# A change to a kernel

A Trainium2 kernel in raw Bass. Each change is traced through the code before it is run; then its result is given, and at the end why.

## The inputs

From the reference program:

~~~python
kernel_name = 'mk_sandwich_d1_jaxref_r4_9a8496'
~~~

The reference program's inputs, by name, type and shape:

~~~text
L0_attn_u: float32 [2, 2048, 256]
L0_attn_in_proj_w: float32 [1024, 256]
L0_attn_out_proj_w: float32 [256, 512]
L0_attn_fwd_conv_w: float32 [512, 1, 4]
L0_attn_fwd_conv_b: float32 [512]
L0_attn_fwd_x_proj_w: float32 [96, 512]
L0_attn_fwd_dt_w: float32 [512, 64]
L0_attn_fwd_dt_b: float32 [512]
L0_attn_fwd_A_log: float32 [512, 16]
L0_attn_fwd_D: float32 [512]
L0_attn_bwd_conv_w: float32 [512, 1, 4]
L0_attn_bwd_conv_b: float32 [512]
L0_attn_bwd_x_proj_w: float32 [96, 512]
L0_attn_bwd_dt_w: float32 [512, 64]
L0_attn_bwd_dt_b: float32 [512]
L0_attn_bwd_A_log: float32 [512, 16]
L0_attn_bwd_D: float32 [512]
L0_ffn_ln1_g: float32 [256]
L0_ffn_ln1_b: float32 [256]
L0_ffn_Wqkv: float32 [256, 768]
L0_ffn_Wproj: float32 [256, 256]
L0_ffn_ln2_g: float32 [256]
L0_ffn_ln2_b: float32 [256]
L0_ffn_Wgate: float32 [256, 8]
L0_ffn_W1: float32 [8, 256, 1024]
L0_ffn_b1: float32 [8, 1024]
L0_ffn_W2: float32 [8, 1024, 256]
L0_ffn_b2: float32 [8, 256]
~~~

## The kernel

This version passes the check below. Parts that the changes do not touch are left out, as marked.

~~~python
from contextlib import ExitStack
import concourse.bass as bass
from concourse import mybir
ACT = mybir.ActivationFunctionType
ALU = mybir.AluOpType
AX_X = mybir.AxisListType.X
F32 = mybir.dt.float32
BF16 = mybir.dt.bfloat16
I32 = mybir.dt.int32
U32 = mybir.dt.uint32
P = 128
B, L, D = 2, 2048, 256
NTOK = B * L
DI = 512
DT = DI // P
NS = 16
TAPS = 4
HALO = TAPS - 1
# ... lines 19 to 24 stand in the diff
KD = D // P
H, HD = 16, 16
E, CAP, FF = 8, 1024, 1024
EPS = 1e-5
# ... lines 29 to 32 left out
class Stage:
# ... lines 34 to 48 left out
    def sb(self, name, shape, dt=F32):
        return self.memory.enter_context(self.nc.sbuf_tensor(f"{self.name}_{name}", shape, dt))
    def ps(self, name, shape, dt=F32):
        return self.memory.enter_context(self.nc.psum_tensor(f"{self.name}_{name}", shape, dt))
    def sems(self, *names):
        made = [self.memory.enter_context(self.nc.semaphore(f"{self.name}_{n}")) for n in names]
        self.used += made
        return made
# ... lines 57 to 60 left out
def make_constants(nc, st):
    k = {
        "ident": st.sb("ident", [P, P]),
# ... lines 64 to 69 left out
        "passed": st.sems("passed")[0],
    }
    with Stage(nc, "const") as s:
        (filled, shaped) = s.sems("filled", "shaped")
        block = s.block()
        @block.gpsimd
        def _(pool):
            pool.memset(k["ident"][:, :], 0.0).then_inc(filled, 1)
# ... lines 78 to 92 left out
def hold(eng, k):
    eng.sem_inc(k["passed"], 1)
def ch_view(ap):
    return ap.rearrange("b (m p) l -> b p m l", p=P)
def tok_view(ap):
    return ap.rearrange("(b c j p) d -> b c p j d", b=B, c=NC, p=P)
def project_inputs(nc, k, u, in_wT, xin, sz, exp_in):
    with Stage(nc, "proj") as s:
# ... lines 101 to 112 left out
        turn = [s.ps(f"turn{i}", [P, C]) for i in range(KD)]
        mmx = [s.ps(f"mmx{i}", [P, C]) for i in range(2)]
        mmz = [s.ps(f"mmz{i}", [P, C]) for i in range(2)]
        loaded_x = s.pool_dma_sems("loaded_x0", "loaded_x1")
        stored_x = s.sems("stored_x0", "stored_x1")
        stored_z = s.sems("stored_z0", "stored_z1")
        (loaded_w, stats_done, mv_done, log_done, rstd_done, xn_done, turned, h_act, h_dve,
         x_mm, z_mm, x_out, z_out, zeroed, pads, clears) = s.sems(
# ... lines 121 to 123 left out
        xview, xinv, szv = tok_view(u), ch_view(xin), tok_view(sz)
        block = s.block()
        @block.sync
        def _(sp):
            sp.dma_start(w[:, :, :], in_wT.rearrange("(k p) m -> p k m", p=P)).then_inc(loaded_w, 16)
            sp.wait_ge(zeroed, 2)
            for b in range(B):
                sp.dma_start(xinv[b, :, :, 0:HALO], zeros[:, :, :]).then_inc(pads, 16)
                sp.dma_start(xinv[b, :, :, HALO + L:], zeros[:, :, :]).then_inc(pads, 16)
# ... lines 133 to 147 left out
        def _(pool):
            pool.memset(zeros[:, :, :], 0.0).then_inc(zeroed, 1)
            pool.memset(cleared[:, :], 0.0).then_inc(zeroed, 1)
            with pool.Fori(0, B) as b:
                for c in range(NC):
# ... lines 153 to 155 left out
                    pool.dma_start(xt[c % 2][:, :, :], xview[b, c]).then_inc(loaded_x[c % 2], 16)
            pool.wait_ge(xn_done, B * NC + 1)
            pool.dma_start(xt[0][:, :, :], xview[0, 0]).then_inc(loaded_x[0], 16)
        @block.vector
        def _(dve):
# ... lines 161 to 164 left out
            def normalize(i, n, nth):
                x = xt[i]
                dve.wait_ge(loaded_x[i], nth * 16 + 16)
# ... lines 168 to 181 left out
            def copy_turned(i, n):
# ... lines 183 to 185 left out
                dve.tensor_copy(hT[i][:, 1, :], turn[1][:, :]).then_inc(h_dve, 1)
# ... lines 187 to 199 left out
        def _(act):
# ... lines 201 to 203 left out
            def serve_ln(n):
                act.preload_act_table_set(EXP_AND_LN)
                act.wait_ge(mv_done, n + 1)
                act.activation(rstd[:, :], mv[:, :, 1], ACT.Ln, bias=k["eps"][:, :]).then_inc(log_done, 1)
                act.wait_ge(log_done, n + 1)
                act.activation(rstd[:, :], rstd[:, :], ACT.Exp, scale=-0.5).then_inc(rstd_done, 1)
            def copy_turned(i, n):
# ... lines 211 to 213 left out
                act.activation(hT[i][:, 0, :], turn[0][:, :], ACT.Copy).then_inc(h_act, 1)
# ... lines 215 to 227 left out
        def _(pe):
# ... lines 229 to 242 left out
            with pe.Fori(0, B) as b:
                for c in range(NC):
# ... lines 245 to 247 left out
                    for m in range(DT):
# ... lines 249 to 255 left out
                        pe.wait_ge(z_out, t * DT + m + 1 + 2 * DT - 2)
                        for q in range(KD):
                            last = pe.matmul(mmz[m % 2][:, :], h[:, q, m * P:(m + 1) * P], w[:, q, DI:],
                                             start=q == 0, stop=q == KD - 1)
# ... lines 260 to 269 stand in the diff
        an = s.sb("an", [P, 2, DT, NS])
        wp = s.sb("wp", [P, 2, DT, PROJ])
        wrk = s.sb("wrk", [RANK, 2, DI])
        xc = [s.sb(f"xc{i}", [P, DT, C]) for i in range(2)]
        dt = [s.sb(f"dt{i}", [P, DT, C]) for i in range(2)]
        dtx = s.sb("dtx", [P, DT, C])
        dtxT = [s.sb(f"dtxT{i}", [P, JT, DI]) for i in range(2)]
        ee = s.sb("ee", [P, DT, C])
# ... lines 278 to 284 stand in the diff
        hC = [s.sb(f"hC{i}", [P, DT, C]) for i in range(2)]
        state = s.sb("state", [P, 2, NS, DT])
        acc = s.ps("acc", [P, JT, DI])
# ... lines 288 to 293 stand in the diff
            "loaded_w", "diags", "a_raw", "a_ready", "fr_mm", "fr_out", "silu_ok", "e_ok", "u_ok", "v_ok", "d_ok",
            "ln_ok", "dt_ok", "front_ok", "stored_c", "bd_ok", "bx_mm", "da_ok", "h_ok", "hc_ok", "saved", "zeroed",
            "acc_ok", "skip_ok", "y_out", "y_stored")
# ... lines 297 to 310 stand in the diff
                back += 1
            return j - back + 1 + HELD_H
        def all_units(eng, body):
            with eng.Fori(0, B) as b:
                for c in range(NC):
                    for d in range(2):
                        body(b, c, d, (b * NC + c) * 2 + d)
        @block.sync
        def _(sp):
# ... lines 320 to 348 stand in the diff
                pool.memset(hC[i][:, :, :], 0.0).then_inc(hc_ok, HELD_HC // 2)
# ... lines 350 to 355 stand in the diff
                pool.wait_ge(saved, b * (2 * NC * NS) + HELD_SAVED)
                hold(pool, k)
                pool.memset(state[:, :, :, :], 0.0).then_inc(zeroed, 1)
                for c in range(NC):
                    for d in range(2):
                        f = (b * NC + c) * 2 + d
                        for n in range(NS):
                            q = f * NS + n
                            h, rows = hh[n % 2], cbc[n // GROUP % 2][:, n % GROUP, :]
                            edge = C - 1 if d == 0 else 0
                            if n % GROUP == 0:
                                pool.wait_ge(loaded_c[n // GROUP % 2], f * 32 + (n // GROUP // 2) * 16 + 16)
                            for half in range(2):
                                ms = slice(2 * half, 2 * half + 2)
                                pool.wait_ge(h_ok, q * DT + 2 * half + 2 + HELD_H)
                                if half:
                                    hold(pool, k)
                                    pool.tensor_copy(state[:, d, n, :], h[:, :, edge]).then_inc(saved, 1)
                                pool.wait_ge(acc_ok, q * DT + 2 * half + 2)
# ... lines 375 to 381 stand in the diff
            def conv_out(d, f, m, group):
                if m == 0 and not (isinstance(f, int) and f < 2):
                    act.wait_ge(skip_ok, f - 1)
                    act.wait_ge(front_ok, f - 1)
                act.wait_ge(fr_mm, group + 1)
                act.activation(xc[d][:, m, :], fr[:, :], ACT.Identity, bias=cb[:, d, m:m + 1]).then_inc(fr_out, 1)
            def silu(d, f, group):
                act.wait_ge(fr_out, group + 1)
                act.activation(xc[d][:, :, :], xc[d][:, :, :], ACT.Silu).then_inc(silu_ok, 1)
                act.preload_act_table_set(EXP_AND_LN)
            def proj_out(f, group):
                if not (isinstance(f, int) and f == 0):
                    act.wait_ge(stored_c, f * 16)
                act.wait_ge(fr_mm, group + 1)
                act.activation(pr[:, :], fr[0:PROJ, :], ACT.Copy).then_inc(fr_out, 1)
            def bt_out(d, group):
                act.wait_ge(fr_mm, group + 1)
                act.activation(bt[d][:, :, :], fr[:, 0:JT * 2 * NS].rearrange("p (j n) -> p j n", j=JT), ACT.Copy
                               ).then_inc(fr_out, 1)
            def dt_out(d, f, m, group):
# ... lines 402 to 409 stand in the diff
            def front_one_plus(f):
                act.wait_ge(e_ok, f + 1)
                act.wait_ge(y_stored, f * 16 + 16)
                act.activation(uu[:, :, :], ee[:, :, :], ACT.Identity, bias=k["one"][:, :]).then_inc(u_ok, 1)
# ... lines 414 to 429 stand in the diff
                js = slice(2 * half, 2 * half + 2)
                if half == 0:
                    act.wait_ge(acc_ok, f * SUB + LAG)
                    act.wait_ge(d_ok, f + 1)
                act.activation(uu[:, js, :], acc[:, js, :], ACT.Copy).then_inc(y_out, 1)
# ... lines 435 to 439 left out
            for m in range(DT):
                conv_out(0, 0, m, m)
            silu(0, 0, 3)
            proj_out(0, 4)
            bt_out(0, 5)
            for m in range(DT):
                dt_out(0, 0, m, 6 + m)
# ... lines 447 to 454 stand in the diff
            act.wait_ge(dt_ok, 1)
            for m in range(DT):
                decay(0, 0, 0, m)
            act.wait_ge(fr_out, 14)
            spread_b(0, 0)
            def unit(b, c, d, f):
                o, g, first = 1 - d, f + 1, f * FR_ALL + FR_BEGIN
                def middle(n):
                    if n == 2:
                        for half in range(2):
                            evacuate(f, half)
                    if n == 3:
# ... lines 467 to 482 stand in the diff
                    if n == 0:
                        silu(o, g, first - 1)
                    if n == 3:
# ... lines 486 to 513 stand in the diff
                        act.wait_ge(dt_ok, g + 1)
                    for m in range(DT):
                        decay(dn, q + 1, at, m)
                    tail(n)
# ... lines 518 to 521 left out
            act.wait_ge(y_stored, 16 * (UNITS + 2))
        @block.vector
        def _(dve):
            dve.wait_ge(loaded_w, 16 * NW)
# ... lines 526 to 535 stand in the diff
            dve.tensor_scalar(an[:, :, :, :], an[:, :, :, :], -1.0, None, ALU.mult).then_inc(a_ready, 1)
            def softplus_low(d, f):
                dve.wait_ge(u_ok, f + 1)
                dve.wait_ge(v_ok, f + 1)
                dve.scalar_tensor_tensor(out=ee[:, :, :], in0=uu[:, :, :], scalar=-1.0, in1=dt[d][:, :, :],
                                         op0=ALU.add, op1=ALU.subtract).then_inc(d_ok, 1)
            def softplus(d, f):
                dve.wait_ge(ln_ok, f + 1)
                dve.wait_ge(d_ok, f + 1)
                dve.scalar_tensor_tensor(out=dt[d][:, :, :], in0=dtx[:, :, :], scalar=0.0, in1=ee[:, :, :],
                                         op0=ALU.max, op1=ALU.subtract).then_inc(dt_ok, 1)
# ... lines 547 to 555 stand in the diff
                dve.wait_ge(bx_mm, f * SUB + j + 1 + HELD_BX)
                dve.wait_ge(da_ok, f * SUB + j + 1)
                if m == 0:
                    dve.wait_ge(saved, q + 1)
                if m % 2 == 0:
                    dve.wait_ge(hc_ok, q * 2 + m // 2 + HELD_HC - 3)
                r = slice(None) if d == 0 else slice(None, None, -1)
                dve.tensor_tensor_scan(hh[n % 2][:, m, r], dA[n % 2][:, m, r], bx[bank(j)][:, r],
# ... lines 564 to 578 stand in the diff
        def _(pe):
# ... lines 580 to 597 stand in the diff
                        pe.wait_ge(silu_ok, f + 1)
                        pe.wait_ge(fr_out, group)
                    last = pe.matmul(fr[0:PROJ, :], wp[:, d, m, :], xc[d][:, m, :], start=m == 0, stop=m == DT - 1)
                    if m == DT - 1:
                        last.then_inc(fr_mm, 1)
            def turn_bc(group):
                pe.wait_ge(fr_out, group)
                hold(pe, k)
                for j in range(JT):
# ... lines 607 to 614 stand in the diff
                if j == 0:
                    pe.wait_ge(front_ok, f + 1)
                pe.wait_ge(fr_out, group)
                for m in range(DT):
# ... lines 619 to 640 stand in the diff
                n, m = a // DT, a % DT
                pe.wait_ge(hc_ok, f * (2 * NS) + 2 * n + m // 2 + 1 + HELD_HC)
                if a == 0:
                    pe.wait_ge(y_out, f * 2 + 2)
                for j in range(JT):
                    last = pe.matmul(acc[:, j, m * P:(m + 1) * P], hC[n % 2][:, m, j * P:(j + 1) * P],
                                     k["ident"][:, :], start=a == 0, stop=False, is_transpose=True,
                                     skip_group_check=True)
                last.then_inc(acc_ok, 1)
            def skip(d, j):
                for m in range(DT):
                    last = pe.matmul(acc[:, j, m * P:(m + 1) * P], xc[d][:, m, j * P:(j + 1) * P],
                                     ddiag[:, d, m, :], start=False, stop=False, skip_group_check=True)
                if j == JT - 1:
                    last.then_inc(skip_ok, 1)
            FIRST = 11
            adds = {j: [j - LAG] for j in range(SUB) if not LAG <= j < 2 * FIRST - LAG}
            for j in range(FIRST, 2 * FIRST - LAG):
# ... lines 659 to 688 stand in the diff
                add(UNITS, a)
def scan_layouts(i):
    import numpy as np
    def both(name, lay):
        return np.ascontiguousarray(np.stack([lay(np.asarray(i[f"{d}_{name}"])) for d in ("fwd", "bwd")], 1))
    def vec(a):
# ... lines 695 to 702 stand in the diff
        "dtb": both("dt_b", vec),
        "alog": both("A_log", lambda a: rows(a.T)),
        "dskip": both("D", vec),
    }
def mix_and_qkv(nc, k, y, sz, u, out_wT, g1, b1, wqkv, rope, x1, xf, qk, va):
    with Stage(nc, "mix") as s:
        yf = [s.sb(f"yf{i}", [P, JT, DI]) for i in range(2)]
        yb = [s.sb(f"yb{i}", [P, JT, DI]) for i in range(2)]
        z = [s.sb(f"z{i}", [P, JT, DI]) for i in range(2)]
        ut = [s.sb(f"ut{i}", [P, JT, D]) for i in range(2)]
        tab = s.sb("tab", [P, 2, NC, JT, 2, HD // 2])
        gated = s.sb("gated", [P, JT, DI])
# ... lines 715 to 732 left out
        turn = [s.ps(f"turn{i}", [P, C]) for i in range(2)]
# ... lines 734 to 737 left out
        loaded = s.sems("loaded0", "loaded1")
        stored_v = s.pool_dma_sems("stored_v0", "stored_v1")
        stored_h = s.sems(*[f"stored_h{i}" for i in range(H // 4)])
        (loaded_w, summed, gated_ok, g_turned, g_out, o_mm, st_ok, mv_ok, log_ok, rstd_ok, n_ok, x1_ok, h_ok,
         h_turned, h_out, qk_mm, v_mm, rc_ok, rot_ok, hi_ok, rest_ok, mid_ok, lo_ok, spread, v_out, hd_turned,
         hd_out, ones_ok, x1_read) = s.sems(
# ... lines 744 to 776 left out
        def _(pool):
# ... lines 778 to 782 left out
            def gate(i, n):
                pool.wait_ge(summed, n + 1)
                pool.wait_ge(g_turned, n * DT)
                pool.tensor_tensor(gated[:, :, :], yf[i][:, :, :], z[i][:, :, :], ALU.mult).then_inc(gated_ok, 1)
# ... lines 787 to 822 left out
        def _(dve):
# ... lines 824 to 841 left out
            def add_up(i, n, nth):
                dve.wait_ge(loaded[i], nth * 64 + 64)
                dve.tensor_tensor(yf[i][:, :, :], yf[i][:, :, :], yb[i][:, :, :], ALU.add).then_inc(summed, 1)
# ... lines 845 to 847 left out
            def make_x1(i, n):
                dve.wait_ge(stored_x1, n * 16)
                normalize(x1t, po, 0, n * 3)
                dve.tensor_tensor(x1t[:, :, :], x1t[:, :, :], ut[i][:, :, :], ALU.add).then_inc(x1_ok, 1)
# ... lines 852 to 877 left out
            def chunk(b, c, t):
                i, nth = c % 2, b * HB + c // 2
                for j in range(JT):
# ... lines 881 to 895 left out
                    dve.wait_ge(hd_turned, t * H)
# ... lines 897 to 907 left out
        def _(act):
# ... lines 909 to 911 left out
            def store_heads(b, c, t, g):
                act.wait_ge(hd_out, t * H + 4 * g + 5)
# ... lines 914 to 917 left out
            def gated_copy(n, m):
                act.wait_ge(g_turned, n * DT + m + 1)
                act.wait_ge(o_mm, n)
                act.activation(gT[:, m, :], turn[m % 2][:, :], ACT.Copy).then_inc(g_out, 1)
            def rstd_of(which, n):
                act.wait_ge(mv_ok, n * 3 + which + 1)
                act.activation(rstd[:, which, :], mv[:, which, :, 1], ACT.Ln, bias=k["eps"][:, :]).then_inc(log_ok, 1)
                act.wait_ge(log_ok, n * 3 + which + 1)
                act.activation(rstd[:, which, :], rstd[:, which, :], ACT.Exp, scale=-0.5).then_inc(rstd_ok, 1)
            def h_copies(n):
                act.wait_ge(v_mm, n * JT)
                for m in range(KD):
                    act.wait_ge(h_turned, n * KD + m + 1)
                    act.activation(hT[:, m, :], turn[m % 2][:, :], ACT.Copy).then_inc(h_out, 1)
            def spread_parts(j, q):
# ... lines 933 to 939 left out
                act.activation(pt[:, 1, :, 4, :], pt[:, 1, :, 3, :], ACT.Copy).then_inc(spread, 1)
# ... lines 941 to 945 left out
            def chunk(b, c, t):
# ... lines 947 to 960 left out
                for h in range(H):
                    g = h // 4
                    act.wait_ge(hd_turned, t * H + h + 1)
                    if h % 4 == 0:
                        act.wait_ge(stored_h[g], t * 32)
                    act.activation(heads[g][:, h % 4, :, :], ph[h % 2][:, :, :], ACT.Copy).then_inc(hd_out, 1)
# ... lines 967 to 976 left out
        def _(pe):
# ... lines 978 to 1008 left out
            def chunk(b, c, t):
# ... lines 1010 to 1029 left out
                for h in range(H):
                    pe.wait_ge(hd_out, t * H + h)
# ... lines 1032 to 1051 left out
def attend(nc, k, qk, va, pick_heads, attnT):
    KT = L // P
    QUAD = C // P
# ... lines 1055 to 1063 left out
    first = [units[shares[st]:shares[st + 1]] for st in range(N2)]
# ... lines 1065 to 1070 left out
    SETS = 4
    with Stage(nc, "attend") as s:
# ... lines 1073 to 1077 left out
        diag = [s.sb(f"diag{i}", [P, QUAD, C]) for i in range(2)]
        pick = s.sb("pick", [P, 2, 64])
# ... lines 1080 to 1093 left out
        loaded = s.sems(*[f"loaded{i}" for i in range(SETS)])
        (loaded_v, loaded_pick, mx_ok, ones_ok, filled, v_ok, s1_mm, s1_read, m_ok, hi_ok, mr_ok, mid_ok, lo_ok, m_turned,
         m_rows, m_in, s2_mm, s2_read, pv_ok, pv_out, added, lden_ok, rden_ok, out_ok) = s.sems(
# ... lines 1097 to 1103 left out
        def prob_buffer(st):
            qc, quad, _ = second[st]
            if quad == qc:
                return diag[qc % 2]
            return full[(qc * (qc - 1) // 2 + quad) % 2]
        def quads_back(st):
            own = prob_buffer(st)
            back = 1
            while prob_buffer((st - 2 * back) % N2) is not own:
                back += 1
            return back
# ... lines 1115 to 1121 stand in the diff
        @block.sync
        def _(sp):
            sp.dma_start(pick[:, :, :], pick_heads).then_inc(loaded_pick, 16)
            sp.dma_start(vall[:, :, :], vav).then_inc(loaded_v, 16)
# ... lines 1126 to 1129 left out
            def head(b, hp, i, n, nth, j, turn):
                load((qk[b, hp * 2 + i, 0], qk[b, hp * 2 + i, 1]), j, n)
            heads(sp, head)
            for j in range(2):
                load((qk[0, j, 0], qk[0, j, 1]), j, B * H + j)
        @block.gpsimd
        def _(pool):
# ... lines 1137 to 1139 left out
            for i in range(2):
                pool.memset(diag[i][:, :, :], 0.0).then_inc(filled, 1)
# ... lines 1142 to 1149 left out
            pool.wait_ge(stored, 16 * B * H // 2)
        @block.vector
        def _(dve):
# ... lines 1153 to 1165 left out
            def split_max(n1):
# ... lines 1167 to 1171 left out
                dve.tensor_scalar(mparts[:, 0, :], m[:, :], -1.0, None, ALU.mult).then_inc(hi_ok, 1)
# ... lines 1173 to 1188 left out
            def normalize(nth, qc):
# ... lines 1190 to 1192 left out
                dve.tensor_tensor(out[:, qc, :], px[0:32, :], rden[:, :], ALU.mult).then_inc(out_ok, 1)
# ... lines 1194 to 1210 left out
        def _(act):
# ... lines 1212 to 1221 left out
            def evacuate(i, n, nth, qc):
                act.wait_ge(pv_ok, (n + 1) * NQ + (ends[qc] + 1) // 2)
                act.wait_ge(added, nth * NC)
                act.activation(sums[i][:, qc, :], pv[:, :], ACT.Copy).then_inc(pv_out, 1)
# ... lines 1226 to 1232 left out
            def head(b, hp, i, n, nth, j, turn):
                for st, (qc, quad, half) in enumerate(second):
# ... lines 1235 to 1237 left out
                    act.wait_ge(s2_mm, (n + SETS - 1) * N2 + st + 1)
# ... lines 1239 to 1255 left out
            act.wait_ge(m_in, (B * H + 2) * 48)
        @block.tensor
        def _(pe):
            pe.sem_inc(s2_mm, (SETS - 1) * N2)
# ... lines 1260 to 1312 left out
            def add(nth, qc):
# ... lines 1314 to 1346 left out
def head_picks():
    import numpy as np
    pick = np.zeros((4, 32, 2, 64), np.float32)
# ... lines 1350 to 1354 left out
def route(nc, k, attnT, xf, wproj, g2, b2, wgate, expert_iota, x3, exp_in, slots, gates):
    with Stage(nc, "route") as s:
        at = [s.sb(f"at{i}", [P, KD, C]) for i in range(2)]
# ... lines 1358 to 1388 left out
        turn = [s.ps(f"turn{i}", [P, C]) for i in range(KD)]
        pg = s.ps("pg", [P, JT, E])
        pc = s.ps("pc", [P, JT + 1, E])
        loaded = s.sems("loaded0", "loaded1")
        sent = s.pool_dma_sems(*[f"sent{i}" for i in range(NC)])
        (stored_x3,) = s.sems("stored_x3")
        (loaded_w, tri0, tri_ok, base_ok, o_mm, x3_ok, st_ok, mv_ok, log_ok, rstd_ok, n_ok, h_ok,
         h_turned, h_out_a, h_out_d, g_mm, max_ok, sub_ok, ex_ok, sum_ok, rec_ok, gt_ok, top_ok, topi_ok,
         chosen_ok, hot_ok, mask_ok, c_mm, rank_ok, prod_ok, place_ok, over_ok, based, slot_ok, send_ok) = s.sems(
# ... lines 1398 to 1411 left out
        def _(sp):
# ... lines 1413 to 1417 left out
            def load(b, c, t, i, nth, nth_n):
                sp.wait_ge(x3_ok, t + 1)
                sp.dma_start(at[i][:, :, :], atv[b, :, :, c * C:(c + 1) * C]).then_inc(loaded[i], 16)
# ... lines 1421 to 1443 left out
        def _(dve):
# ... lines 1445 to 1447 left out
            def make_x3(i, n):
                dve.wait_ge(o_mm, n + 1)
                dve.wait_ge(stored_x3, n * 16)
                dve.tensor_tensor(x3t[:, :, :], po[:, :, :], xt[i][:, :, :], ALU.add).then_inc(x3_ok, 1)
# ... lines 1452 to 1612 left out
def run_experts(nc, k, exp_in, w1, b1, w2, b2, exp_out):
    ST = CAP // P
    CH = CAP // C
    FT = FF // P
    with Stage(nc, "experts") as s:
# ... lines 1618 to 1625 left out
        turn = [s.ps(f"turn{i}", [P, C]) for i in range(KD * CH)]
        ph = [s.ps(f"ph{i}", [P, C]) for i in range(2)]
        py = [s.ps(f"py{i}", [P, D]) for i in range(2)]
# ... lines 1629 to 1718 left out
def combine(nc, k, exp_out, slots, gates, x3, x1, out):
    with Stage(nc, "combine") as s:
        idx = k["offsets"]
        gt = [s.sb(f"gt{i}", [P, JT, 2]) for i in range(2)]
        rows = [s.sb(f"rows{i}", [P, JT, 2, D]) for i in range(2)]
# ... lines 1724 to 1813 left out
def sandwich_block(nc, a, out):
    def scratch(name, shape, dt=F32):
        return nc.dram_tensor(f"scratch_{name}", shape, dt, kind="Internal").ap()
    xin = scratch("xin", (B, DI, L + 2 * HALO))
    sz = scratch("sz", (NTOK, DI))
    y = scratch("y", (2 * B * NC + 1, P, JT, DI))
    crows = scratch("crows", (2, NS, C))
# ... lines 1821 to 1870 left out
~~~

## The check

Each version is built for the chip and then run in the instruction-level simulator with its race detector on. The run must end, and the outputs must be finite and agree with the reference within bounds. A version can fail by a data race, a semaphore race, a deadlock, NaN or inf, wrong values, a read of memory that it has not written, or a refusal by the build. The simulator fills memory that was never written with NaN and refuses most reads of bytes that still belong to an earlier tile. The race detector takes semaphore waits and drains, with what follows from them, as order. Queue order serves between TensorE's matmuls and transposes, except in the row-tile case below; on another engine it does not order a compute instruction's write after an earlier compute instruction's read, whatever the distance. It also counts as data races, when nothing orders them, two engines on one PSUM bank and 32-partition quadrant, reads included; two matmuls from different row tiles of one tiling mode into one bank and quadrant; and two Pool instructions in which different Q7 cores both read or both write the same 16 partitions, the cores being counted from each operand's start partition. A wait on an engine's compute instruction covers its earlier compute instructions. Most reads of SBUF or PSUM bytes last written under another tensor's name are refused, padding included.

## Change 1, to the kernel above

~~~diff
--- before.py
+++ after.py
@@ -19,6 +19,8 @@
 RANK = 64
 PROJ = RANK + 2 * NS
 GROUP = 4
+STRIP = P // TAPS
+COLS = P // STRIP
 C = 512
 NC = L // C
 JT = C // P
@@ -260,10 +262,11 @@
                         last.then_inc(z_mm, 1)
 def scan_channels(nc, k, xin, crows, y, convw, convb, xpw, dtw, dtb, alog, dskip):
     with Stage(nc, "scan") as s:
-        xw = [s.sb(f"xw{i}", [P, DT, C + HALO]) for i in range(2)]
-        diag = s.sb("diag", [P, 2, DT, TAPS, P])
+        xs = [s.sb(f"xs{i}", [P, COLS, C]) for i in range(2)]
+        pick = s.sb("pick", [P, STRIP])
+        taps = s.sb("taps", [P, 2, DT, COLS, STRIP])
         ddiag = s.sb("ddiag", [P, 2, DT, P])
-        cw = s.sb("cw", [P, 2, DT, TAPS])
+        cw = s.sb("cw", [P, 2, DT, COLS])
         cb = s.sb("cb", [P, 2, DT])
         db = s.sb("db", [P, 2, DT])
         dk = s.sb("dk", [P, 2, DT])
@@ -278,7 +281,7 @@
         uu = s.sb("uu", [P, DT, C])
         pr = s.sb("pr", [PROJ, C])
         bt = [s.sb(f"bt{i}", [P, JT, 2 * NS]) for i in range(2)]
-        dBxT = [s.sb(f"dBxT{i}", [P, JT, DI]) for i in range(2)]
+        dBxT = [s.sb(f"dBxT{i}", [P, JT, DI]) for i in range(3)]
         cbc = [s.sb(f"cbc{i}", [P, GROUP, C]) for i in range(2)]
         dA = [s.sb(f"dA{i}", [P, DT, C]) for i in range(2)]
         hh = [s.sb(f"hh{i}", [P, DT, C]) for i in range(2)]
@@ -288,6 +291,7 @@
         bx = [s.ps(f"bx{i}", [P, C]) for i in range(3)]
         fr = s.ps("fr", [P, C])
         loaded_x = s.sems("loaded_x0", "loaded_x1")
+        (picked, relu_ok) = s.sems("picked", "relu_ok")
         loaded_c = s.sems("loaded_c0", "loaded_c1")
         (loaded_w, diags, a_raw, a_ready, fr_mm, fr_out, silu_ok, e_ok, u_ok, v_ok, d_ok, ln_ok, dt_ok, front_ok,
          stored_c, bd_ok, bx_mm, da_ok, h_ok, hc_ok, saved, zeroed, acc_ok, skip_ok, y_out, y_stored) = s.sems(
@@ -297,14 +301,22 @@
         NW = 7
         SUB = NS * DT
         UNITS = B * NC * 2
-        xinv = ch_view(xin)
+        xinv = xin.rearrange("b (m g r) l -> b m r g l", g=COLS, r=STRIP)
         block = s.block()
         FR_PROJ, FR_BT, FR_DT, FR_NEXT, FR_TURN, FR_LAST, FR_ALL = 0, 1, 2, 6, 9, 13, 14
         FR_BEGIN = 18
         HELD_HC, HELD_H, HELD_SAVED, HELD_BX = 16, 8, 2, 8
         LAG = 8
+        AT_DT, AT_NEXT, AT_TURN, AT_LAST, AT_SKIP = (18, 21, 24, 27), (30, 36, 41), (49, 51, 53, 55), 58, (14, 16, 19, 22)
         def bank(j):
             return 1 if j == SUB - 1 else j % 3
+        def turned_slot(n):
+            return 1 if n == NS - 1 else n % 3
+        def turned_free(n):
+            back = 1
+            while turned_slot((n - back) % NS) != turned_slot(n):
+                back += 1
+            return (n - back + 1) * DT + HELD_BX
         def bank_free(j):
             back = 1
             while bank((j - back) % SUB) != bank(j):
@@ -320,29 +332,51 @@
             for dst, src in ((cw[:, :, :, :], convw), (cb[:, :, :], convb), (db[:, :, :], dtb), (dk[:, :, :], dskip),
                              (an[:, :, :, :], alog), (wp[:, :, :, :], xpw), (wrk[:, :, :], dtw)):
                 sp.dma_start(dst, src).then_inc(loaded_w, 16)
-            def load_x(b, c, d):
+            def load_x(b, c, d, m):
                 at = c * C if d == 0 else (NC - 1 - c) * C + HALO
-                sp.dma_start(xw[d][:, :, :], xinv[b, :, :, at:at + C + HALO]).then_inc(loaded_x[d], 16)
-            for d in range(2):
-                load_x(0, 0, d)
+                for tap in range(TAPS):
+                    o = at + tap
+                    sp.dma_start(xs[m % 2][tap * STRIP:(tap + 1) * STRIP, :, :], xinv[b, m, :, :, o:o + C]
+                                 ).then_inc(loaded_x[m % 2], 16)
+            def store_c(f, d):
+                sp.wait_ge(fr_out, f * FR_ALL + 5)
+                sp.dma_start(crows[d], pr[RANK:RANK + NS, :]).then_inc(stored_c, 16)
+            def load_c(f, d, g):
+                sp.wait_ge(hc_ok, (f * NS + g * GROUP - 2 * GROUP) * 2 + 2 * GROUP + HELD_HC)
+                sp.dma_start(cbc[g % 2][:, :, :],
+                             crows[d:d + 1, g * GROUP:(g + 1) * GROUP, :].broadcast_to([P, GROUP, C])
+                             ).then_inc(loaded_c[g % 2], 16)
+            for m in range(2):
+                load_x(0, 0, 0, m)
+            for m in range(2, DT):
+                sp.wait_ge(fr_mm, m - 1)
+                load_x(0, 0, 0, m)
+            for m in range(2):
+                sp.wait_ge(fr_mm, m + 3)
+                load_x(0, 0, 1, m)
+            for m in range(2, DT):
+                sp.wait_ge(fr_mm, 14 + m - 1)
+                load_x(0, 0, 1, m)
             with sp.Fori(0, B) as b:
                 for c in range(NC):
                     for d in range(2):
                         f = (b * NC + c) * 2 + d
-                        sp.wait_ge(fr_mm, f * FR_ALL + 4)
+                        first = f * FR_ALL + FR_BEGIN
+                        nb, nc_ = (b, c + 1) if c + 1 < NC else (1 - b, 0)
+                        store_c(f, d)
+                        sp.wait_ge(stored_c, f * 16 + 16)
+                        for g in range(2):
+                            load_c(f, d, g)
+                        sp.wait_ge(fr_mm, first)
                         hold(sp, k)
-                        if c + 1 < NC:
-                            load_x(b, c + 1, d)
-                        else:
-                            load_x(1 - b, 0, d)
-                        sp.wait_ge(fr_out, f * FR_ALL + 5)
-                        sp.dma_start(crows[d], pr[RANK:RANK + NS, :]).then_inc(stored_c, 16)
-                        sp.wait_ge(stored_c, f * 16 + 16)
-                        for g in range(NS // GROUP):
-                            sp.wait_ge(hc_ok, (f * NS + g * GROUP - 2 * GROUP) * 2 + 2 * GROUP + HELD_HC)
-                            sp.dma_start(cbc[g % 2][:, :, :],
-                                         crows[d:d + 1, g * GROUP:(g + 1) * GROUP, :].broadcast_to([P, GROUP, C])
-                                         ).then_inc(loaded_c[g % 2], 16)
+                        for m in range(2):
+                            load_x(nb, nc_, d, m)
+                        for g in range(2, 4):
+                            load_c(f, d, g)
+                        for m in range(2, DT):
+                            sp.wait_ge(fr_mm, first + FR_NEXT + m - 1)
+                            hold(sp, k)
+                            load_x(nb, nc_, d, m)
         @block.gpsimd
         def _(pool):
             for i in range(2):
@@ -350,6 +384,7 @@
             pool.sem_inc(saved, HELD_SAVED)
             def front_relu_and_e(d, g):
                 pool.wait_ge(e_ok, g + 1)
+                pool.wait_ge(relu_ok, (g + 1) * DT)
                 pool.tensor_tensor(dt[d][:, :, :], dt[d][:, :, :], ee[:, :, :], ALU.add).then_inc(v_ok, 1)
             front_relu_and_e(0, 0)
             with pool.Fori(0, B) as b:
@@ -375,7 +410,7 @@
                                 pool.tensor_tensor(hC[n % 2][:, ms, :], h[:, ms, :],
                                                    rows.unsqueeze(1).broadcast_to([P, 2, C]), ALU.mult
                                                    ).then_inc(hc_ok, 1)
-                            if n == 7:
+                            if n == 6:
                                 front_relu_and_e(1 - d, f + 1)
         @block.scalar
         def _(act):
@@ -402,8 +437,7 @@
                 if m == 0 and not (isinstance(f, int) and f == 0):
                     act.wait_ge(dt_ok, f)
                 act.wait_ge(fr_mm, group + 1)
-                act.activation(ee[:, m, :], fr[:, :], ACT.Abs, bias=db[:, d, m:m + 1])
-                act.activation(dt[d][:, m, :], fr[:, :], ACT.Relu, bias=db[:, d, m:m + 1]).then_inc(fr_out, 1)
+                act.activation(ee[:, m, :], fr[:, :], ACT.Abs, bias=db[:, d, m:m + 1]).then_inc(fr_out, 1)
             def front_exp(f, group):
                 act.wait_ge(fr_out, group + 1)
                 act.activation(ee[:, :, :], ee[:, :, :], ACT.Exp, scale=-1.0).then_inc(e_ok, 1)
@@ -414,16 +448,13 @@
             def front_log(f):
                 act.wait_ge(u_ok, f + 1)
                 act.activation(dtx[:, :, :], uu[:, :, :], ACT.Ln).then_inc(ln_ok, 1)
-            def turned_out(d, f, j, group):
-                act.wait_ge(fr_mm, group + 1)
-                act.activation(dtxT[d][:, j, :], fr[:, :], ACT.Copy).then_inc(fr_out, 1)
             def decay(d, q, n, m):
                 act.wait_ge(h_ok, q * DT + m + 1)
                 act.activation(dA[n % 2][:, m, :], dt[d][:, m, :], ACT.Exp, scale=an[:, d, m, n:n + 1]
                                ).then_inc(da_ok, 1)
             def spread_b(d, n):
                 for j in range(JT):
-                    last = act.activation(dBxT[n % 2][:, j, :], dtxT[d][:, j, :], ACT.Copy,
+                    last = act.activation(dBxT[turned_slot(n)][:, j, :], dtxT[d][:, j, :], ACT.Copy,
                                           scale=bt[d][:, j, NS + n:NS + n + 1])
                 last.then_inc(bd_ok, 1)
             def evacuate(f, half):
@@ -447,8 +478,6 @@
             front_exp(0, 9)
             front_one_plus(0)
             front_log(0)
-            for j in range(JT):
-                turned_out(0, 0, j, 10 + j)
             for m in range(DT):
                 conv_out(1, 1, m, 14 + m)
             act.wait_ge(a_ready, 1)
@@ -467,16 +496,16 @@
                         proj_out(g, first + FR_PROJ)
                     if n == 4:
                         bt_out(o, first + FR_BT)
-                    if n == 6:
-                        dt_out(o, g, 2, first + FR_DT + 2)
+                    if n in (5, 6):
+                        dt_out(o, g, n - 4, first + FR_DT + n - 4)
+                    if n == 7:
+                        front_exp(g, first + FR_DT + 3)
                     if n == 8:
-                        conv_out(d, f + 2, 0, first + FR_NEXT)
-                    if n == 10:
-                        conv_out(d, f + 2, 1, first + FR_NEXT + 1)
-                    if n == 13:
-                        turned_out(o, g, 1, first + FR_TURN + 1)
-                    if n == 14:
-                        turned_out(o, g, 3, first + FR_TURN + 3)
+                        front_one_plus(g)
+                    if n == 9:
+                        front_log(g)
+                    if n == 11:
+                        conv_out(d, f + 2, 2, first + FR_NEXT + 2)
                     if n == 15:
                         conv_out(d, f + 2, 3, first + FR_LAST)
                 def tail(n):
@@ -486,28 +515,16 @@
                         store(f)
                     if n == 4:
                         dt_out(o, g, 0, first + FR_DT)
-                    if n == 5:
-                        dt_out(o, g, 1, first + FR_DT + 1)
                     if n == 6:
                         dt_out(o, g, 3, first + FR_DT + 3)
-                    if n == 7:
-                        front_exp(g, first + FR_DT + 3)
-                    if n == 8:
-                        front_one_plus(g)
-                    if n == 9:
-                        front_log(g)
-                    if n == 11:
-                        conv_out(d, f + 2, 2, first + FR_NEXT + 2)
-                    if n == 12:
-                        turned_out(o, g, 0, first + FR_TURN)
-                    if n == 13:
-                        turned_out(o, g, 2, first + FR_TURN + 2)
+                    if n in (8, 9):
+                        conv_out(d, f + 2, n - 8, first + FR_NEXT + n - 8)
                 for n in range(NS):
                     q = f * NS + n
                     dn, at = (d, n + 1) if n + 1 < NS else (o, 0)
                     if n + 1 == NS:
                         act.wait_ge(fr_out, first + FR_TURN + JT)
-                    act.wait_ge(bx_mm, q * DT + HELD_BX)
+                    act.wait_ge(bx_mm, f * SUB + turned_free(n + 1 if n + 1 < NS else NS))
                     spread_b(dn, at)
                     middle(n)
                     if n + 1 == NS:
@@ -526,10 +543,15 @@
             dve.sem_inc(y_stored, 16)
             dve.sem_inc(h_ok, HELD_H)
             dve.tensor_scalar(an[:, :, :, :], an[:, :, :, :], 80.0, None, ALU.min).then_inc(a_raw, 1)
+            for t in range(TAPS):
+                rows = slice(t * STRIP, (t + 1) * STRIP)
+                last = dve.tensor_copy(pick[rows, :], k["ident"][rows, rows])
+            last.then_inc(picked, 1)
+            dve.wait_ge(picked, 1)
             for d in range(2):
                 for m in range(DT):
-                    for j in range(TAPS):
-                        dve.tensor_scalar(diag[:, d, m, j, :], k["ident"][:, :], cw[:, d, m, j:j + 1], None, ALU.mult)
+                    for g in range(COLS):
+                        dve.tensor_scalar(taps[:, d, m, g, :], pick[:, :], cw[:, d, m, g:g + 1], None, ALU.mult)
                     dve.tensor_scalar(ddiag[:, d, m, :], k["ident"][:, :], dk[:, d, m:m + 1], None, ALU.mult)
             dve.memset(acc[:, :, :], 0.0).then_inc(diags, 1)
             dve.wait_ge(a_raw, 2)
@@ -547,9 +569,22 @@
             def times_x(d, f):
                 dve.wait_ge(dt_ok, f + 1)
                 dve.tensor_tensor(dtx[:, :, :], dt[d][:, :, :], xc[d][:, :, :], ALU.mult).then_inc(front_ok, 1)
+            def relu(d, f, m, group):
+                if m == 0 and not (isinstance(f, int) and f == 0):
+                    dve.wait_ge(dt_ok, f)
+                dve.wait_ge(fr_mm, group + 1)
+                dve.tensor_scalar(dt[d][:, m, :], fr[:, :], db[:, d, m:m + 1], 0.0, ALU.add, ALU.max
+                                  ).then_inc(relu_ok, 1)
+            def turned_out(d, j, group):
+                dve.wait_ge(fr_mm, group + 1)
+                dve.tensor_copy(dtxT[d][:, j, :], fr[:, :]).then_inc(fr_out, 1)
+            for m in range(DT):
+                relu(0, 0, m, 6 + m)
             softplus_low(0, 0)
             softplus(0, 0)
             times_x(0, 0)
+            for j in range(JT):
+                turned_out(0, j, 10 + j)
             def scan(d, f, n, m):
                 j = n * DT + m
                 q = f * NS + n
@@ -564,15 +599,23 @@
                                        state[:, d, n, m:m + 1], ALU.mult, ALU.add).then_inc(h_ok, 1)
             def unit(b, c, d, f):
                 o, g = 1 - d, f + 1
+                first = f * FR_ALL + FR_BEGIN
                 dve.wait_ge(zeroed, b + 1)
                 for n in range(NS):
                     for m in range(DT):
                         scan(d, f, n, m)
+                        at = n * DT + m
+                        if at in AT_DT:
+                            i = AT_DT.index(at)
+                            relu(o, g, i, first + FR_DT + i)
+                        if at in AT_TURN:
+                            i = AT_TURN.index(at)
+                            turned_out(o, i, first + FR_TURN + i)
+                    if n == 8:
+                        softplus_low(o, g)
                     if n == 9:
-                        softplus_low(o, g)
+                        softplus(o, g)
                     if n == 10:
-                        softplus(o, g)
-                    if n == 11:
                         times_x(o, g)
             all_units(dve, unit)
         @block.tensor
@@ -580,18 +623,16 @@
             pe.wait_ge(loaded_w, 16 * NW)
             pe.sem_inc(bx_mm, HELD_BX)
             pe.wait_ge(diags, 1)
-            def conv(d, group, nth, m, taps):
-                for j in taps:
-                    if j == 0:
-                        if m == 0:
-                            pe.wait_ge(loaded_x[d], nth * 16 + 16)
-                        if not (isinstance(group, int) and group == 0):
-                            pe.wait_ge(fr_out, group)
-                    o = j if d == 0 else HALO - j
-                    last = pe.matmul(fr[:, :], diag[:, d, m, j, :], xw[d][:, m, o:o + C], start=j == 0,
-                                     stop=j == TAPS - 1)
-                    if j == TAPS - 1:
-                        last.then_inc(fr_mm, 1)
+            def conv(d, group, u, m):
+                pe.wait_ge(loaded_x[m % 2], (u * 2 + m // 2 + 1) * 16 * TAPS)
+                if not (isinstance(group, int) and group == 0):
+                    pe.wait_ge(fr_out, group)
+                if m == 0 and not (isinstance(u, int) and u == 0):
+                    pe.wait_ge(relu_ok, (u - 1) * DT + DT if not isinstance(u, int) else DT)
+                for g in range(COLS):
+                    last = pe.matmul(fr[g * STRIP:(g + 1) * STRIP, :], taps[:, d, m, g, :], xs[m % 2][:, g, :],
+                                     start=True, stop=True, skip_group_check=True)
+                last.then_inc(fr_mm, 1)
             def proj(d, f, group, steps):
                 for m in steps:
                     if m == 0:
@@ -607,8 +648,10 @@
                     last = pe.transpose(fr[:, j * 2 * NS:(j + 1) * 2 * NS], pr[RANK:PROJ, j * P:(j + 1) * P],
                                         k["ident"][RANK:PROJ, RANK:PROJ])
                 last.then_inc(fr_mm, 1)
-            def dt_of(d, m, group):
+            def dt_of(d, f, m, group):
                 pe.wait_ge(fr_out, group)
+                if m:
+                    pe.wait_ge(relu_ok, f * DT + m)
                 pe.matmul(fr[:, :], wrk[:, d, m * P:(m + 1) * P], pr[0:RANK, :], start=True, stop=True
                           ).then_inc(fr_mm, 1)
             def turn_dtx(f, j, group):
@@ -619,22 +662,22 @@
                     last = pe.transpose(fr[:, m * P:(m + 1) * P], dtx[:, m, j * P:(j + 1) * P], k["ident"][:, :])
                 last.then_inc(fr_mm, 1)
             for m in range(DT):
-                conv(0, m, 0, m, range(TAPS))
+                conv(0, m, 0, m)
             proj(0, 0, 4, range(DT))
             turn_bc(5)
             for m in range(DT):
-                dt_of(0, m, 6 + m)
+                dt_of(0, 0, m, 6 + m)
             for j in range(JT):
                 turn_dtx(0, j, 10 + j)
             for m in range(DT):
-                conv(1, 14 + m, 0, m, range(TAPS))
+                conv(1, 14 + m, 1, m)
             def inject(d, f, j):
                 n, m = j // DT, j % DT
                 if m == 0:
                     pe.wait_ge(bd_ok, f * NS + n + 1)
                 pe.wait_ge(h_ok, f * SUB + bank_free(j))
                 for t in range(JT):
-                    last = pe.transpose(bx[bank(j)][:, t * P:(t + 1) * P], dBxT[n % 2][:, t, m * P:(m + 1) * P],
+                    last = pe.transpose(bx[bank(j)][:, t * P:(t + 1) * P], dBxT[turned_slot(n)][:, t, m * P:(m + 1) * P],
                                         k["ident"][:, :])
                 last.then_inc(bx_mm, 1)
             def add(f, a):
@@ -659,30 +702,27 @@
                 adds[j] = [2 * (j - FIRST), 2 * (j - FIRST) + 1]
             def unit(b, c, d, f):
                 o, g, first = 1 - d, f + 1, f * FR_ALL + FR_BEGIN
-                nth = b * NC + c + 1
                 for j in range(SUB):
                     if 7 <= j < 11:
                         proj(o, g, first + FR_PROJ, [j - 7])
                     if j == 15:
                         turn_bc(first + FR_BT)
-                    if j in (18, 22, 25, 27):
-                        m = (18, 22, 25, 27).index(j)
-                        dt_of(o, m, first + FR_DT + m)
-                    if 30 <= j < 34:
-                        conv(d, first + FR_NEXT, nth, 0, [j - 30])
-                    if 36 <= j < 40:
-                        conv(d, first + FR_NEXT + 1, nth, 1, [j - 36])
-                    if 42 <= j < 46:
-                        conv(d, first + FR_NEXT + 2, nth, 2, [j - 42])
-                    if j in (49, 51, 53, 55):
-                        turn_dtx(g, (j - 49) // 2, first + FR_TURN + (j - 49) // 2)
-                    if 57 <= j < 61:
-                        conv(d, first + FR_LAST, nth, 3, [j - 57])
+                    if j in AT_DT:
+                        m = AT_DT.index(j)
+                        dt_of(o, g, m, first + FR_DT + m)
+                    if j in AT_NEXT:
+                        m = AT_NEXT.index(j)
+                        conv(d, first + FR_NEXT + m, f + 2, m)
+                    if j in AT_TURN:
+                        t = AT_TURN.index(j)
+                        turn_dtx(g, t, first + FR_TURN + t)
+                    if j == AT_LAST:
+                        conv(d, first + FR_LAST, f + 2, 3)
                     inject(d, f, j)
                     for a in adds.get(j, []):
                         add(f, a)
-                    if j in (14, 16, 20, 23):
-                        skip(d, (14, 16, 20, 23).index(j))
+                    if j in AT_SKIP:
+                        skip(d, AT_SKIP.index(j))
             pe.wait_ge(hc_ok, HELD_HC)
             all_units(pe, unit)
             for a in range(-LAG, 0):
@@ -695,8 +735,10 @@
         return a.reshape(DT, P).T
     def rows(a):
         return a.T.reshape(DT, P, -1).transpose(1, 0, 2)
+    def taps(d):
+        return np.asarray(i[f"{d}_conv_w"])[:, 0, :].reshape(DT, COLS, STRIP, TAPS).transpose(3, 2, 0, 1)
     return {
-        "convw": both("conv_w", lambda a: rows(a[:, 0, :].T)),
+        "convw": np.ascontiguousarray(np.stack([taps("fwd"), taps("bwd")[::-1]], 2).reshape(P, 2, DT, COLS)),
         "convb": both("conv_b", vec),
         "xpw": both("x_proj_w", lambda a: rows(np.concatenate([a[:RANK], a[RANK + NS:], a[RANK:RANK + NS]]))),
         "dtw": both("dt_w", lambda a: a.T),
@@ -1115,7 +1157,7 @@
         block = s.block()
         def heads(eng, body):
             with eng.Fori(0, B) as b:
-                with eng.Fori(0, H // SETS) as turn:
+                for turn in range(H // SETS):
                     for j in range(SETS):
                         hp = turn * (SETS // 2) + j // 2
                         body(b, hp, j % 2, b * H + turn * SETS + j, b * (H // 2) + hp, j, b * (H // SETS) + turn)
~~~

### Trace

1. Hunks in diff order.
 - Constants: STRIP = 32, COLS = 4.
 - Scan buffers: `xw` becomes `xs` [P,4,512] ×2, `diag` becomes `pick` [P,32] and `taps` [P,2,4,4,32], and `cw` ends in COLS.
 - `dBxT` goes from 2 to 3 buffers.
 - New semaphores `picked` and `relu_ok`.
 - `xinv` view, AT_* tuples, `turned_slot`, `turned_free`.
 - SP: four strip loads per m, with `store_c` and `load_c` reordered.
 - Pool: waits `relu_ok`; `front_relu_and_e` moves from n = 7 to n = 6.
 - ACT: the Relu leaves `dt_out`, `turned_out` leaves ACT, `spread_b` takes three slots, and middle/tail are rescheduled.
 - DVE: builds `pick` and `taps`, gains `relu` and `turned_out` reading PSUM `fr`, and softplus runs one n earlier.
 - PE: strip `conv`, extra `relu_ok` waits, new positions.
 - `scan_layouts`: convw layout.
 - `attend`: `turn` becomes a Python loop.

2. Space. `xw` held 2·8240 = 16480 B and `xs` holds 16384. `diag` held 16384; `taps` is 4096 and `pick` 128. The third `dBxT` adds 8192. The net is a reduction of 4064 B, so no overflow arises here.

3. Is the convolution still the same sum? Partition tap·32+r of `xs[m%2][:, g, :]` holds channel m·128+g·32+r at offset at+tap. `pick` stacks four 32×32 identities, because `k["ident"][rows, rows]` is a diagonal block. `cw` at that partition is conv_w[channel, tap], from `.transpose(3, 2, 0, 1)`. So the matmul for g sums four taps into fr partitions 32g..32g+31. For d = 1 the old code used weight j at offset 3−j, and `taps("bwd")[::-1]` gives the same pairing. Values agree.

4. Are the four matmuls legal in one bank? Each has K = 128, so one row tile, and column tiles 0/32/64/96. The Trainium skill's PSUM page says different column tiles may access one bank at once on disjoint partitions; only row tiles may not. Each `start=True` clears bits in its own quadrant. Closed.

5. Is `xs` overwritten while being read?
 - Prologue: unit 0, m = 2 waits `fr_mm` ≥ 1 (conv 0 done). Unit 1, m = 0 waits ≥ 3 (conv 2 done). Unit 1, m = 2 waits ≥ 15 (group 14 done).
 - Main, f = 0: m = 0,1 wait ≥ 18 (group 17, the last conv of unit 1). m = 2 waits 18+6+1 = 25 (group 24, conv m = 0 of unit 2). m = 3 waits 26.
 - Counts: u = 2, m = 0 waits (4+0+1)·64 = 320. Before it, units 0 and 1 put 4·64 on that parity, and this load brings 320. Each earlier set was waited to its full count. Closed.

6. Can SP's new order block PE? `load_c(f, d, 3)` waits `hc_ok` f·32+32, which is Pool through n = 7. That Pool step needs add 23, which PE issues at j = 31. Convs at j = 30 and 36 use m = 0,1, loaded before `load_c` 2 and 3. The m = 2 conv is at j = 41. No cycle.

7. `dBxT` slots: n = 6 uses slot 0, last used by n = 3; the wait is (6−3+1)·4+8 = 24, exactly injects through n = 3. n = 15 uses slot 1 after n = 13, so 14·4+8 = 64. At the unit's end, `turned_free(NS)` evaluates `turned_slot(16)` = 1, although the real slot is 0. With back = 1 it gives 72, so all 64 injects of the unit must end. This is stricter than needed. PE reaches j = 63 without ACT's last `conv_out`, since no `fr` group follows 58 within that unit, and dA for n = 15 was already produced. No cycle.

8. `fr_out` now counts from two engines. `turned_out` on DVE and the others on ACT each wait `fr_mm` ≥ group+1, and PE opens the next group only after `fr_out` ≥ group. Increments therefore alternate through PE, so a threshold names one group. Closed.

9. The new reader of `fr`: who else touches the bank in the dt groups? ACT does
 `act.wait_ge(fr_mm, group + 1)` then `act.activation(ee[:, m, :], fr[:, :], ACT.Abs, ...).then_inc(fr_out, 1)`.
 DVE does `dve.wait_ge(fr_mm, group + 1)` then `dve.tensor_scalar(dt[d][:, m, :], fr[:, :], ..., ALU.add, ALU.max).then_inc(relu_ok, 1)`.
 In the prologue, m = 0, group 6: both wait `fr_mm` ≥ 7 and both become ready on the same matmul's completion. Both read all 128 partitions of the one bank `fr`.

10. Is there an order between these two reads through another semaphore? `relu` does not wait `fr_out`, and its only other wait is `dt_ok`, skipped for f = 0 and shared with ACT otherwise. `dt_out` does not wait `relu_ok`. The `relu_ok` waits sit on Pool (`(g + 1) * DT`) and on PE (`dt_of`, `conv` at m = 0). `dt_of` for m+1 waits both `fr_out` and `relu_ok`, which joins the two readers afterwards and protects the matmul's write, but does not separate Abs from relu. In the main loop, f = 0, m = 1, group 21: ACT in `middle(5)` and DVE after scan 21 have the same two waits and again no edge.

11. Does read against read matter? The PSUM page of the Trainium skill says any two engines on one bank and quadrant at once collide, ScalarE read with VectorE read included. The check counts it as a data race, reads included. Before the change Abs and Relu were both on ACT, so this pair did not exist.

12. Remaining places. The order relu → Pool add is kept by `relu_ok` ≥ (g+1)·4. Conv at m = 0 for u = f+2 waits (f+1)·4+4, all relus of unit f+1. For the dt schedule, relu 0 follows scan 18 and `dt_of` 1 sits at j = 21; ACT's `dt_out` 0 comes in tail(4), after decay for n = 5, so scans up to 23 have their dA. `pick` is waited on by `picked` before `taps` reads it, and `diags` is attached to a later DVE instruction, which covers the earlier ones. The `attend` loop only turns `turn` into integers; left-out lines there cannot be checked.

13. Weighing. Arithmetic, slots, loads and progress hold on the printed lines. The one fault is the unordered ACT Abs and DVE relu on bank `fr`, present from the first dt group of the scan prologue and independent of schedule, since no semaphore path joins them. The forecast is a data race report of the PSUM bank kind.

Verdict before the run: it fails with a data race (chance of passing: 4 in 100).

### Result

The version failed with a data race.

~~~text
PsumBankConflict: PSUM bank conflict (core 0): Activation READ(scan_fr) and the earlier DVE READ(scan_fr) both use PSUM bank 7, partitions 0-31, and nothing orders them: the earlier instruction is DVE instruction #197 and engine Activation is only synchronized with DVE instructions through #195.
Prior Instruction I-9107 : DVE TensorScalarPtr wait:S[scan_fr_mm]>=7 out=[dt.float32@scan_dt0_set:[[2048, 128], [1, 512]]] in=[dt.float32@scan_fr_set:[[512, 128], [1, 512]], dt.float32@scan_db_set:[[8, 128], [1, 1]], 0] op0=AluOpType.add reverse0=False op1=AluOpType.max reverse1=False apply_transpose=False is_tensor_scalar_addr=False is_scalar_tensor_tensor=False is_tensor_tensor_scan=False negate_second_output=False  update:S[scan_relu_ok]++1
Current Instruction I-4849 : ACT Activation wait:S[scan_fr_mm]>=7 out=[dt.float32@scan_ee_set:[[2048, 128], [1, 512]]] in=[dt.float32@scan_fr_set:[[512, 128], [1, 512]], dt.float32@scan_db_set:[[8, 128], [1, 1]], 1, 0] func=ActivationFunctionType.Abs  update:S[scan_fr_out]++1
~~~

## Trying a fix

Steps 9 to 11 found this fault: DVE #197 is `relu`, the Activation is Abs in `dt_out`; both wait `scan_fr_mm` >= 7 and read bank 7. Synchronization through #195 misses #197. Making `relu` wait for Abs through `fr_out` supplies the order for every group.

~~~diff
--- before.py
+++ after.py
@@ -573,5 +573,5 @@
                 if m == 0 and not (isinstance(f, int) and f == 0):
                     dve.wait_ge(dt_ok, f)
-                dve.wait_ge(fr_mm, group + 1)
+                dve.wait_ge(fr_out, group + 1)
                 dve.tensor_scalar(dt[d][:, m, :], fr[:, :], db[:, d, m:m + 1], 0.0, ALU.add, ALU.max
                                   ).then_inc(relu_ok, 1)
~~~

Abs increments `fr_out` after its `fr_mm` wait, so `relu` follows both the matmul and Abs; PE already joins on `relu_ok`. Deadlock is the new risk: Abs 0 to 3 need PE positions 18, 21, 24, 27 and scans only through 15, 18, 21, 24, all before the relu that waits. No count or space changes. A fault hidden until now, perhaps in left-out lines, remains the main doubt. Chance of passing: 80 in 100.

The patched version passed the check.

The pass confirms that no race or deadlock remains on the simulated paths; the patched version was not run on a chip. The patch cures the fault: the simulated program now runs `relu` only after Abs has read `fr`. It gives up the overlap of those two reads and keeps the Relu on DVE. The `relu_ok` waits on Pool and PE must stay, since Abs increments `fr_out` before `relu` reads `fr`, so that count does not show that `relu` is done. No other printed place needs mending, and no run tested the other hunks alone.

## Why change 1 failed

Two engines that access one PSUM bank and 32-partition quadrant need an order between them even when both only read. The rule is in the check's text and on the Trainium skill's PSUM page. Before the change, Abs and Relu both stood on ACT, so no second engine was involved.

On hardware the fault can be real: the page reports ScalarE-read with VectorE-read raising `PSUM_COLLISION` and returning wrong data when they overlap. Here one completion releases both reads; neither version was run on a chip.

The trace in hindsight. Steps 9 and 11 hold and decided it, as does the conclusion of step 10. One detail of step 10 is false: it says that at m = 1 ACT and DVE "have the same two waits". The `dt_ok` wait stands under `if m == 0` in both helpers, so there each has one, `fr_mm` ≥ 22. The other recounts hold: 4064 B saved, 320 for `loaded_x`, 24, 64 and 72 for `turned_free`, and 32f+32 for `load_c`. The patched version leaves the strip convolution and `dBxT` slots of steps 3 to 7 in place, and its pass supports their closings in the simulator. Step 12 left the `attend` body open because its lines are left out.

To carry over. When one of two accesses to a PSUM bank and quadrant moves to another engine, reads included, check that a wait or a chain of waits makes one of the two follow the other; a shared wait on the producing matmul, or a later join at the next matmul, does not order them.
